# Transformer block: causal self-attention, cross-attention and feed-forward with layer norms

A Trainium2 kernel in raw Bass, and a series of changes to it. Each change is traced through the code, then its result is given.

Activations stay in `xs`, and queries and keys are split into three bf16 parts, written to DRAM and loaded back as 96 stacked rows of `q_stack` and `k_self` or `k_ctx`, 16 rows to each (query part, key part) pair. For each of eight groups of four heads the tensor engine first computes scores for the row maxima; GpSimd splits the negated maxima into three parts, which the sync queue loads as rows 96 to 98 of `q_stack`. `score` then multiplies all 99 rows, ScalarE takes the exponential into one of three slots of `probs`, and `product` sums values and ones through `v_group` into PSUM. Self-attention and cross-attention run the same code with the semaphore sets `S1` and `S2`, each engine walking the list `a.pe`. Every order between engines comes from explicit semaphore counts, and several tensors share the SBUF bytes of `stacks` and `arena_p`.

## The inputs

The reference program's inputs, by name, type and shape:

~~~text
x: float32 [2, 1024, 256]
ctx_1024: float32 [2, 77, 256]
L0_xattn_Wq_s: float32 [16, 256, 16]
L0_xattn_bq_s: float32 [16, 16]
L0_xattn_Wk_s: float32 [16, 256, 16]
L0_xattn_bk_s: float32 [16, 16]
L0_xattn_Wv_s: float32 [16, 256, 16]
L0_xattn_bv_s: float32 [16, 16]
L0_xattn_W1: float32 [256, 256]
L0_xattn_b1: float32 [256]
L0_xattn_g1: float32 [256]
L0_xattn_be1: float32 [256]
L0_xattn_Wq_c: float32 [16, 256, 16]
L0_xattn_bq_c: float32 [16, 16]
L0_xattn_Wk_c: float32 [16, 256, 16]
L0_xattn_bk_c: float32 [16, 16]
L0_xattn_Wv_c: float32 [16, 256, 16]
L0_xattn_bv_c: float32 [16, 16]
L0_xattn_W2: float32 [256, 256]
L0_xattn_b2: float32 [256]
L0_xattn_g2: float32 [256]
L0_xattn_be2: float32 [256]
L0_xattn_g3: float32 [256]
L0_xattn_be3: float32 [256]
L0_xattn_Wf1: float32 [256, 1024]
L0_xattn_bf1: float32 [1024]
L0_xattn_Wf2: float32 [1024, 256]
L0_xattn_bf2: float32 [256]
~~~

## The kernel

This version passes the check below. Parts that the changes do not touch are left out, as marked.

~~~python
from contextlib import ExitStack
import concourse.bass as bass
from concourse import mybir
ALU = mybir.AluOpType
ACT = mybir.ActivationFunctionType
AX = mybir.AxisListType
F32 = mybir.dt.float32
F32R = mybir.dt.float32r
BF16 = mybir.dt.bfloat16
P = 128
B, T, C, H, D = 2, 1024, 256, 16, 16
S_CTX = 77
FF = 4 * C
EPS = 1e-5
HI, LO = 0, 1
PASSES = [(HI, HI), (HI, LO), (LO, HI)]
KC = C // P
CHUNK = 512
CT = CHUNK // P
NCH = B * T // CHUNK
TILES = T // P
GH = 4
NG = B * H // GH
GW = GH * D
PARTS = 3
QP = [0, 0, 0, 1, 1, 2]
KP = [0, 1, 2, 0, 1, 0]
ROWS = D * len(QP)
Q_RUNS = [(0, 0, 3), (3, 1, 2), (5, 2, 1)]
K_RUNS = [(0, 0, 3), (3, 0, 2), (5, 0, 1)]
ROWS_S = ROWS + PARTS
SCALE = float(D) ** 0.5
NEG = -1e30
BANK = 512
M_BANKS = 3
S_BANKS = 3
P_SLOTS = 3
BQ_S, BK_S, BQ_C, BK_C, G1, BE1, G2, BE2, G3, BE3, BF1 = 0, 2, 4, 6, 8, 10, 12, 14, 16, 18, 20
NCOLS = 20 + FF // P
# ... lines 40 to 130 left out
    def first_unit(self, ui):
        return sum(u[0] < ui for u in self.units)
    def pieces_to(self, step):
        g, ui = divmod(step, self.n_steps)
        return self.n_pieces * g + sum(p[0] <= ui for p in self.pieces)
    def unit_width(self, u):
        ui, _, k = self.units[u]
        return min(BANK, self.steps[ui][1] - k * BANK)
    def unit_index(self, g, ui):
        return g * len(self.units) + self.first_unit(ui)
    def behind(self, what, g, u):
        lag, unit = self.moves[what]
        return g - lag if g >= lag and u == unit else None
    def left(self, what):
        return range(NG - self.moves[what][0], NG)
    def step_end(self, g, u):
        ui = self.units[u][0]
        return ui if u + 1 == len(self.units) or self.units[u + 1][0] != ui else None
    def probs_slot(self, g, ui):
        return (self.n_steps * g + ui + (not self.causal)) % P_SLOTS
SELF = Attention(True, T, buffers=3, lead=1.35, gap=0.12, rows=[(6.8, 6.9, 7.15), (7.3, 7.4, 7.6)])
CROSS = Attention(False, S_CTX, buffers=5, lead=2.3, gap=0.5, rows=[(7.05, 7.15, 7.55), (7.6, 7.7, 7.99)])
ACT_NORMS = [0, 1, 2, 3, 2 * NCH, 2 * NCH + 1]
SELF_EARLY = [14, 18, 22, 26, 30, 36, 44]
CROSS_EARLY = [12, 16]
def at_least(eng, sem, value):
    if not isinstance(value, int) or value > 0:
        eng.wait_ge(sem, value)
def build(nc, x, w_qkv, w_ctx, w_mid, w_f1, w_f2, ctx_t, cols, rows, out):
    x_d = x.rearrange("b t c -> (b t) c").rearrange("(n p) c -> p n c", p=P)
    out_d = out.rearrange("b t c -> (b t) c").rearrange("(n p) c -> p n c", p=P)
    q_dram = nc.dram_tensor("q_parts", (PARTS, NG, GW, T), BF16).ap()
    k_dram = nc.dram_tensor("k_parts", (PARTS, NG, GW, T), BF16).ap()
    qc_dram = nc.dram_tensor("qc_parts", (PARTS, NG, GW, T), BF16).ap()
    recip_dram = nc.dram_tensor("recip_rows", (2, NG // 2, 2 * GH, T), F32).ap()
    kc_dram = nc.dram_tensor("kc_parts", (PARTS, NG, GW, S_CTX), BF16).ap()
    with ExitStack() as ctx:
        def sb(name, shape, dt=F32):
            return ctx.enter_context(nc.sbuf_tensor(name, shape, dt))
        def sem(name):
            return ctx.enter_context(nc.semaphore(name))
# ... lines 172 to 187 left out
        with ExitStack() as self_only:
            arena_v = self_only.enter_context(nc.sbuf_tensor("arena_v", [P, NG * TILES * GW], F32))
# ... lines 190 to 202 left out
        neg_r = sb("neg_r", [P, GH * TILES])
        shift = sb("shift", [P, PARTS, GH * TILES], BF16)
        shift_t = sb("shift_t", [PARTS * GH * TILES, P], BF16)
        parts = sb("parts", [P, 4, PARTS, CHUNK], BF16)
        stats = sb("stats", [P, CT, 6])
        mean_var = sb("mean_var", [P, 2, CT, 2])
        veps = sb("veps", [P, 2, CT])
        rstd = sb("rstd", [P, 2, CT])
        neg_mean = sb("neg_mean", [P, 2, CT])
        xn = sb("xn", [P, 2, CT, C])
        with ExitStack() as attention_only:
            stacks = attention_only.enter_context(nc.sbuf_tensor("stacks", [ROWS_S, 6, GH, T], BF16))
            arena_p = attention_only.enter_context(nc.sbuf_tensor("arena_p", [P, P_SLOTS * GH * T], F32))
        q_stack = stacks[:, 0:5, :, :]
        k_self = stacks[:, 3:6, :, :]
        k_ctx = stacks[:, 5, :, :].rearrange("p h t -> p (h t)")[:, 0:NG * GH * S_CTX]\
            .rearrange("p (g h t) -> p g h t", g=NG, h=GH)
        probs = arena_p[:, :].rearrange("p (s h t) -> p s h t", s=P_SLOTS, h=GH)
        wf2r = sb("wf2r", [P, 2, FF // P, C], F32R)
        hid_r = sb("hid_r", [P, 2, FF // P, CHUNK], F32R)
        xn_r = sb("xn_r", [P, 2, 2, KC, CHUNK], F32R)
        sb("scratch_place", [P, 4 * 1024])
        wqkv_r = sb("wqkv_r", [P, 2, KC, 3 * C], F32R)
        at = [4 * 1024]
        def scratch(*shape):
            n = 1
            for s in shape:
                n *= s
            a = arena_p[:, at[0]:at[0] + n]
            at[0] += n
            names = "abcd"[:len(shape)]
            if len(shape) == 1:
# ... lines 235 to 240 left out
        ps = ctx.enter_context(nc.psum_tensor("ps", [P, 8, 512], F32))
        acc = ps[:, 6:8, :].rearrange("p b (j c) -> p (b j) c", c=C)
        out_region = ps[:, 6:8, :].rearrange("p b n -> p (b n)")
        def m_bank(use):
            return ps[:, S_BANKS + use % M_BANKS, :]
# ... lines 246 to 290 left out
        U_KC, U_QC, U_H = 4 * NCH, 4 * NCH + 2, 4 * NCH + 2 + 2 * NCH
# ... lines 292 to 307 left out
        def parts_landed(u):
            return 16 * sum(2 if U_KC <= v < U_QC else 1 for v in range(u % 4, u + 1, 4))
        def unit_bank(u):
            if u < U_KC:
                return (2, 6, 7, 2)[u % 4]
            return (2, 6)[u % 2] if u < U_H else 2 + u % 4
# ... lines 314 to 328 left out
        def _(sp):
# ... lines 330 to 332 left out
            for n in range(1, NCH):
                sp.dma_start(xs[:, n * CT:(n + 1) * CT, :], x_d[:, n * CT:(n + 1) * CT, :]).then_inc(x_in[n], 16)
                if n == 1:
                    sp.dma_start(row[:, :, :], rows.rearrange("(o r) c -> o r c", o=1).to_broadcast([P, 5, C]))\
                        .then_inc(row_in, 16)
            sp.dma_start(wctx[:, :, :], w_ctx.rearrange("(k p) n -> p k n", p=P)).then_inc(ctx_in, 16)
            sp.dma_start(ctxt[:, :, :], ctx_t.rearrange("(k p) n -> p k n", p=P)).then_inc(ctx_in, 16)
            sp.dma_start(wmid[:, :, :], w_mid.rearrange("(k p) n -> p k n", p=P)).then_inc(mid_in, 16)
            def store_parts(u):
                width, _, dsts = split_unit(u)
                sp.wait_ge(split_p, u + 1)
                for dst, c0, w in dsts:
                    sp.dma_start(dst, parts[:, u % 4, :, c0:c0 + w]).then_inc(parts_out[u % 4], 16)
            def load_blocks(src, dst, which, gs, arrived, lo=0, hi=None, blks=range(len(QP))):
                for blk in blks:
                    r0, n = next((b * D + blk - b, n) for b, _, n in Q_RUNS if b <= blk < b + n)
                    sp.dma_start(dst[r0:r0 + (D - 1) * n + 1:n, :, lo:hi],
                                 src[which[blk], gs, :, lo:hi].rearrange("g (d h) t -> d g h t", d=D))\
                        .then_inc(arrived, 16)
            def load_half(half):
                lo, hi = half * CHUNK, (half + 1) * CHUNK
                arrived = S1.q_in[0] if half else half_in
                for slot in range(2):
                    sp.wait_ge(parts_out[slot], parts_landed(4 * half + slot))
                load_blocks(q_dram, q_stack[:, 0, :, :], QP, slice(0, 1), arrived, lo, hi)
                load_blocks(k_dram, k_self[:, 0, :, :], KP, slice(0, 1), arrived, lo, hi)
            def load_run(src, dst, g, arrived, blk, part, n, same):
                rows_of = src[part:part + (1 if same else n), g, :, :].rearrange("p (d h) t -> d p (h t)", d=D)
                sp.dma_start(dst[blk * D:(blk + n) * D, :, :].rearrange("p h t -> p (h t)"),
                             rows_of.to_broadcast([D, n, GH * T]) if same else rows_of).then_inc(arrived, 16)
            def load_stacks(a, s, g, runs=range(2 * len(Q_RUNS))):
                par = g % a.nb
                at_least(sp, s.scores, len(a.units) * (g - a.nb + 1))
                for n in runs:
                    if n < len(Q_RUNS):
                        load_run(q_dram if a.causal else qc_dram, q_stack[0:ROWS, par, :, :], g, s.q_in[par],
                                 *Q_RUNS[n], True)
                    elif a.causal:
                        load_run(k_dram, k_self[0:ROWS, par, :, :], g, s.q_in[par], *K_RUNS[n - len(Q_RUNS)], False)
            def attention(a, s, lo, hi=None):
                def load_shift(g):
                    sp.wait_ge(s.max_read, a.use_at["shift", g] + 1)
                    for k in range(PARTS):
                        n = GH * TILES
                        dst = q_stack[ROWS + k:ROWS + k + 1, g % a.nb, :, :]
                        sp.dma_start(dst.rearrange("o h (i t) -> o (h i) t", t=P), shift_t[k * n:(k + 1) * n, :])\
                            .then_inc(s.shift_in[g % a.nb], 16)
                def store_recips(g):
                    if g % 2 == 0:
                        return
                    sp.wait_ge(s.recips_done, g // 2 + 1)
                    dst = recip_dram[0 if a.causal else 1, g // 2]
                    sp.dma_start(dst.rearrange("h (s c) -> (h s) c", c=sums.shape[1]), sums[:, :])\
                        .then_inc(s.recips_stored, 16)
                def spread_recips(g):
                    if g % 2 == 0:
                        return
                    dst = recip_dram[0 if a.causal else 1, g // 2]
                    sp.wait_ge(s.recips_stored, 16 * (g // 2 + 1))
                    at_least(sp, s.heads_done, g // 2)
                    sp.dma_start(recips[:, :], dst.rearrange("h (o t) -> h o t", o=1).to_broadcast([2 * GH, D, T]))\
                        .then_inc(s.recips_in, 16)
                for op, *what in a.pe[lo:hi]:
                    if op == "m" and a.uses[what[0]][0] == "shift":
                        load_shift(a.uses[what[0]][1])
                    if op == "score" and a.behind("packed", *what) is not None:
                        pack_sums(sp, a, s, a.behind("packed", *what))
                        pack_heads(sp, a, s, a.behind("packed", *what))
                    if op == "score" and a.behind("stored", *what) is not None:
                        store_recips(a.behind("stored", *what))
                    if op == "score" and a.behind("spread", *what) is not None:
                        spread_recips(a.behind("spread", *what))
                    if a.causal and op == "score" and what[0] == NG - 1 and a.step_end(*what) == 1:
                        sp.wait_ge(S1.v_set, NG)
                        sp.dma_start(wf1, w_f1.rearrange("(k p) n -> p k n", p=P)).then_inc(ff_in, 16)
                        sp.dma_start(wf2, w_f2.rearrange("(k p) n -> p k n", p=P)).then_inc(ff_in, 16)
                    if op == "score" and what[0] and what[1] in a.load_at:
                        blk = a.load_at.index(what[1])
                        if what[0] - 1 + a.nb < NG:
                            load_stacks(a, s, what[0] - 1 + a.nb, [blk])
                        if a.causal and what[0] == NG - 2:
                            sp.wait_ge(S1.scores, len(a.units) * (NG - 2))
                            load_blocks(kc_dram, k_ctx.rearrange("p g h t -> p (g h) t"), KP, slice(0, NG), S2.k_in,
                                        blks=[blk])
                if hi is None:
                    if not a.causal:
                        pack_sums(sp, a, s, NG - 2)
                        pack_heads(sp, a, s, NG - 2)
                    pack_heads(sp, a, s, NG - 1)
                    for g in range(NG):
                        if g in a.left("stored"):
                            store_recips(g)
                        if g in a.left("spread"):
                            spread_recips(g)
            def wait_parts(units):
                for slot in range(4):
                    sp.wait_ge(parts_out[slot], parts_landed(max(u for u in range(units) if u % 4 == slot)))
            for u in range(U_QC):
                if u in (NCH, 2 * NCH):
# ... lines 432 to 436 left out
            load_stacks(SELF, S1, 2)
            wait_parts(U_QC)
            attention(SELF, S1, 0)
            for n in range(NCH):
# ... lines 441 to 444 left out
                if n == 1:
                    wait_parts(U_QC + NCH)
                if n >= 1 and n < NCH - 1:
                    load_stacks(CROSS, S2, 2 * n - 2)
# ... lines 449 to 452 left out
            for n in range(NCH):
                for half in range(2):
                    sp.wait_ge(acc_read, 2 * a_at["f", n] + half + 1)
                    t0 = n * CT + 2 * half
                    sp.dma_start(out_d[:, t0:t0 + 2, :], xs[:, t0:t0 + 2, :]).then_inc(out_done, 16)
            sp.wait_ge(out_done, 16 * 2 * NCH)
        @block.gpsimd
        def _(pool):
            c = [0]
            def made(ins, n=1):
                ins.then_inc(consts, 1)
                c[0] += 1
            made(pool.memset(identf[:, :], 0.0))
            made(pool.memset(identb[:, :], 0.0))
            made(pool.memset(maskb[:, :], 0.0))
            made(pool.memset(neghalf[:, :], -0.5))
            pool.wait_ge(consts, 4)
            for m in (identf, identb):
                made(pool.affine_select(out=m[:, :], in_=m[:, :], compare_op=ALU.not_equal, fill=1.0, base=0,
# ... lines 472 to 489 left out
            def add_bias(k):
                n = k % NCH
                r = (B1, B2, BF2)[k // NCH]
                pool.wait_ge(ln_done, CT * (k + 1))
                if k == 0:
                    pool.wait_ge(row_in, 16)
                for j in range(CT):
                    xt = xs[:, n * CT + j, :]
                    ins = pool.tensor_tensor(xt, xt, row[:, r, :], ALU.add)
                ins.then_inc(bias_added, 1)
            def third_parts(*units):
                for u in units:
                    width, _, _ = split_unit(u)
                    p = parts[:, u % 4, :, 0:width]
                    pool.wait_ge(split_b, u + 1)
                    pool.tensor_tensor(p[:, 2, :], rest[:, u % 4, 0:width], p[:, 1, :], ALU.subtract)\
                        .then_inc(split_p, 1)
            def weight_halves(high, low, w, done):
                pool.tensor_copy(high, w).then_inc(done, 1)
                pool.wait_ge(done, 1)
                pool.tensor_tensor(low, w, high, ALU.subtract).then_inc(done, 1)
            def attention(a, s, lo=0, hi=None):
                def set_v(g):
                    pool.wait_ge(acc_read, 2 * a_at["v", 1 + 2 * (g // (NG // B))] + 2 if a.causal
                                 else 2 * a_at["vc", 0] + 2)
                    if a.causal:
                        at_least(pool, s.pv, a.n_pieces * (g - 1))
                        src = v_self[:, g, :, :].rearrange("p i (h d) -> p i h d", d=D)
                        dst = v_group[:, g % 2, :, :, 0::2]
                    else:
                        src = v_ctx[:, :, :].rearrange("p g (h d) -> p g h d", d=D)
                        dst = v_group[0:S_CTX, 0, :, :, 0::2]
                    pool.tensor_copy(dst, src).then_inc(s.v_set, 1)
                def split_shift(g):
                    pool.wait_ge(s.maxima, g + 1)
                    m = max_a[:, g % 2, :, :].rearrange("p h i -> p (h i)")
                    base = 5 * g
                    pool.tensor_scalar(neg_m[:, :], m, -1.0, None, ALU.mult).then_inc(s.shift_step, 1)
                    pool.wait_ge(s.shift_step, base + 1)
                    pool.tensor_copy(shift[:, 0, :], neg_m[:, :]).then_inc(s.shift_step, 1)
                    pool.wait_ge(s.shift_step, base + 2)
                    pool.tensor_tensor(neg_r[:, :], neg_m[:, :], shift[:, 0, :], ALU.subtract)\
                        .then_inc(s.shift_step, 1)
                    pool.wait_ge(s.shift_step, base + 3)
                    pool.tensor_copy(shift[:, 1, :], neg_r[:, :]).then_inc(s.shift_step, 1)
                    pool.wait_ge(s.shift_step, base + 4)
                    pool.tensor_tensor(shift[:, 2, :], neg_r[:, :], shift[:, 1, :], ALU.subtract)\
                        .then_inc(s.shift_step, 1)
                def mask(g, ui):
                    pool.wait_ge(s.exps, a.unit_index(g, ui + 1))
                    for i, q0, w, off in a.steps[ui][0]:
                        blk = probs[:, a.probs_slot(g, ui), :, off:off + P]
                        pool.affine_select(out=blk, in_=blk, compare_op=ALU.is_ge, fill=0.0, base=0,
                                           pattern=[[0, GH], [1, P]], channel_multiplier=-1).then_inc(s.masked, 1)
                if lo == 0:
                    set_v(0)
                for op, *what in a.pe[lo:hi]:
                    if op == "m" and a.uses[what[0]] == ("chunk", a.uses[what[0]][1], len(a.chunks) - 1):
                        g = a.uses[what[0]][1]
                        split_shift(g)
                        if not a.causal and g in (NG - 5, NG - 4):
                            add_bias(NCH + 2 + g - (NG - 5))
                        if not a.causal and g == NG - 1:
                            pool.wait_ge(ff_in, 32)
                            weight_halves(*wf1r, wf1, wf1_halves)
                    if op == "norm":
                        ln_root((NCH if a.causal else 2 * NCH) + what[0])
                    if op == "score" and a.causal and a.step_end(*what) is not None:
                        mask(what[0], a.step_end(*what))
                        if a.step_end(*what) == 0 and what[0] + 1 < NG:
                            set_v(what[0] + 1)
            made(pool.memset(v_group[:, :, :, :, 1::2], 1.0))
            def low_half(k):
                for kc in range(KC):
                    pool.wait_ge(tp_read, 2 * k + kc + 1)
                    pool.tensor_tensor(xn_r[:, LO, k % 2, kc, :], xn_t[:, k % 2, kc, :], xn_r[:, HI, k % 2, kc, :],
                                       ALU.subtract).then_inc(xn_low_a, 1)
# ... lines 567 to 570 left out
            low_half(1)
            add_bias(0)
            third_parts(*range(0, 4))
            low_half(2)
            ln_root(3)
            add_bias(1)
            third_parts(*range(4, 8))
            low_half(3)
            add_bias(2)
            third_parts(*range(8, 12))
            add_bias(3)
            pool.wait_ge(bias_added, NCH)
            made(pool.memset(k_self[ROWS:ROWS_S, :, :, :], 1.0))
            pool.wait_ge(consts, 9)
            third_parts(*range(12, U_QC))
            attention(SELF, S1)
            add_bias(NCH)
            add_bias(NCH + 1)
            third_parts(*range(U_QC, U_QC + 4))
            ln_root(NCH + 2)
            ln_root(NCH + 3)
            third_parts(U_QC + 4, U_QC + 5)
            attention(CROSS, S2, 0, CROSS_EARLY[1])
            third_parts(U_QC + 6, U_QC + 7)
            attention(CROSS, S2, CROSS_EARLY[1])
            pool.wait_ge(S2.pv, CROSS.n_pieces * NG)
            pool.wait_ge(xn_low, KC)
            weight_halves(wf2r[:, HI], wf2r[:, LO], wf2, wf2_halves)
            add_bias(2 * NCH)
            add_bias(2 * NCH + 1)
            for k in range(2 * NCH + 2, 3 * NCH):
# ... lines 602 to 604 left out
        def _(act):
            def copy_norm(k):
                i, p = k, k % 2
                gcol, bcol = ((G1, BE1), (G2, BE2), (G3, BE3))[k // NCH]
                for kc in range(KC):
                    act.wait_ge(tp_full, 2 * i + kc + 1)
                    if kc == 0 and 2 <= k < NCH:
                        act.wait_ge(acc_full, 2 * a_at["v", k - 2] + 2)
                    if kc == 0 and NCH + 2 <= k < 2 * NCH:
                        act.wait_ge(ring_full, U_QC + 2 * (k - NCH - 2) + 2)
                    if kc == 0 and 2 * NCH + 2 <= k:
                        act.wait_ge(ring_full, U_H + 8 * (k - 2 * NCH - 2) + 8)
# ... lines 617 to 633 left out
            def second_part(u):
                width, _, _ = split_unit(u)
                act.wait_ge(split_v, u + 1)
                nc.scalar.activation(parts[:, u % 4, 1, 0:width], rest[:, u % 4, 0:width], ACT.Copy)\
                    .then_inc(split_b, 1)
# ... lines 639 to 644 left out
            def attention(a, s):
                def exp(g, u):
                    ui, h, k = a.units[u]
                    unit, width = len(a.units) * g + u, a.unit_width(u)
                    if u == 0 or a.units[u - 1][0] != ui:
                        step = a.n_steps * g + ui
                        if step >= P_SLOTS:
                            act.wait_ge(s.pv, a.pieces_to(step - P_SLOTS))
                    act.wait_ge(s.scores, unit + 1)
                    nc.scalar.activation(probs[0:a.kp, a.probs_slot(g, ui), h, k * BANK:k * BANK + width],
                                         ps[0:a.kp, unit % S_BANKS, 0:width], ACT.Exp, scale=SCALE)\
                        .then_inc(s.exps, 1)
                def copy_out(g, n):
                    act.wait_ge(s.pv, a.n_pieces * g + (n + 1) * a.n_pieces // a.n_copies)
                    if n == 0:
                        at_least(act, s.sums_in[g % 2], 16 * (g // 2))
                        at_least(act, s.heads_in[g % 2], 16 * (g // 2))
                    w = T // a.n_copies
                    nc.scalar.activation(out_t[:, g % 2, n * w:(n + 1) * w], out_region[:, n * w:(n + 1) * w],
                                         ACT.Copy).then_inc(s.out_copied, 1)
                for op, *what in a.pe:
                    if op == "norm" and not a.causal and what[0] == 0:
                        apply_norm(2 * NCH)
                    if op == "score":
                        exp(*what)
                    if op == "score" and a.causal and a.step_end(*what) == 0 and what[0]:
                        copy_out(what[0] - 1, 0)
                    if op == "score" and not a.causal and what[1] % GH == GH - 1 and what[0]:
                        copy_out(what[0] - 1, what[1] // GH)
                if not a.causal:
                    copy_norm(2 * NCH)
                for n in range(a.n_copies):
                    copy_out(NG - 1, n)
                pack_sums(act, a, s, NG - 1)
# ... lines 679 to 729 left out
        def _(pe):
# ... lines 731 to 739 left out
            def ring_free(u):
# ... lines 741 to 751 left out
                elif u < U_H:
                    n, hh = divmod(u - U_QC, 2)
                    if hh and n >= 2:
                        pe.wait_ge(acc_read, 2 * a_at["w", 2 * NCH - 1] + 1)
                    if n:
                        pe.wait_ge(split_v, u - 1)
                elif u - 4 >= U_H:
                    pe.wait_ge(hid_done, u - 4 - U_H + 1)
            def project(u, k, weights, rhs, width, n_terms=KC):
                ring_free(u)
                for t in range(n_terms):
                    ins = nc.tensor.matmul(ps[:, unit_bank(u), 0:width], weights(t), rhs(t),
                                           start=(t == 0), stop=(t == n_terms - 1))
                ins.then_inc(ring_full, 1)
            def rows_product(key, lhs_t, rhs, n_k):
                i = a_at[key]
                for half in range(2):
# ... lines 769 to 771 left out
                    if half == 0 and key == ("w", NCH + 2):
                        pe.wait_ge(split_v, U_QC + 4)
                    for j in (2 * half, 2 * half + 1):
                        for k in range(n_k):
                            ins = nc.tensor.matmul(acc[:, j, :], lhs_t(k, j), rhs(k), start=(k == 0),
                                                   stop=(k == n_k - 1))
                    ins.then_inc(acc_full, 1)
            def qkv(n):
                p = n % 2
# ... lines 781 to 794 left out
            def context():
# ... lines 796 to 800 left out
                pe.wait_ge(acc_read, 2 * i)
                pe.wait_ge(split_v, U_QC)
                for b in range(B):
                    for kc in range(KC):
                        ins = nc.tensor.matmul(acc[0:S_CTX, 2 * b, :], ctxt[:, kc, b * S_CTX:(b + 1) * S_CTX],
                                               wctx[:, kc, C:2 * C], start=(kc == 0), stop=(kc == KC - 1))
                    ins.then_inc(acc_full, 1)
            def attention(a, s, lo, hi=None):
                def k_rows(n, g, h, lo, hi):
                    return (k_self[0:n, g % a.nb, h, lo:hi] if a.causal else k_ctx[0:n, g, h, lo:hi])
                def chunk(use, g, c):
# ... lines 812 to 814 left out
                    elif c == (a.late_chunk if g == 0 else 0):
                        n_loads = len(Q_RUNS) * (1 + a.causal) * (g // a.nb + 1)
                        if a.causal and g % a.nb == 0:
                            n_loads += 2 * (len(QP) - len(Q_RUNS))
                        pe.wait_ge(s.q_in[g % a.nb], 16 * n_loads)
                        if g == 0 and not a.causal:
                            pe.wait_ge(s.k_in, 16 * len(KP))
# ... lines 822 to 831 left out
                def shift_rows(use, g):
                    pe.wait_ge(s.shift_step, 5 * (g + 1))
                    dst = m_bank(use).bitcast(BF16)[0:PARTS * GH * TILES, 0:P]
                    return nc.tensor.transpose(dst, shift[:, :, :].rearrange("p a b -> p (a b)"), identb[:, :])
                def rows(use, n, half):
                    pe.wait_ge(s.heads_done, KC)
                    if a.causal and n == 0:
                        pe.wait_ge(mid_in, 16)
                    w0 = W1 if a.causal else W2
                    for j in range(2):
                        t0 = n * CHUNK + (2 * half + j) * P
                        for kc in range(KC):
                            ins = nc.tensor.matmul(m_bank(use)[:, j * C:(j + 1) * C], heads_out[:, kc, t0:t0 + P],
                                                   wmid[:, kc, w0:w0 + C], start=(kc == 0), stop=(kc == KC - 1))
                    return ins
                def score(g, u):
                    ui, h, k = a.units[u]
                    unit = len(a.units) * g + u
                    if u == 0:
                        pe.wait_ge(s.shift_in[g % a.nb], 16 * PARTS * (g // a.nb + 1))
                    at_least(pe, s.exps, unit - S_BANKS + 1)
                    for i, q0, w, off in a.steps[ui][0]:
                        lo, hi = max(off, k * BANK), min(off + w, (k + 1) * BANK)
                        if lo < hi:
                            keys = min(P, a.keys - i * P)
                            ins = nc.tensor.matmul(ps[0:keys, unit % S_BANKS, lo - k * BANK:hi - k * BANK],
                                                   k_rows(ROWS_S, g, h, i * P, i * P + keys),
                                                   q_stack[:, g % a.nb, h, q0 + lo - off:q0 + hi - off],
                                                   start=True, stop=True)
                    ins.then_inc(s.scores, 1)
                def product(g, n):
                    ui, parts_of = a.pieces[n]
                    tiles = a.steps[ui][0]
                    if a.causal:
                        masked = [tiles[m][0] for m, bank in parts_of if tiles[m][1] // BANK == bank]
                        pe.wait_ge(s.exps, a.unit_index(g, ui + 1))
                        if masked:
                            pe.wait_ge(s.masked, a.kt * g + masked[-1] + 1)
                    else:
                        pe.wait_ge(s.exps, len(a.units) * g + GH * (n + 1))
                    if ui == 0:
                        pe.wait_ge(s.v_set, g + 1 if a.causal else 1)
                        at_least(pe, s.out_copied, g if a.causal else a.n_copies * (g - 1) + n + 1)
                    slot = a.probs_slot(g, ui)
                    for m, bank in parts_of:
                        i, q0, w, off = tiles[m]
                        lo, hi = max(q0, BANK * bank), BANK * (bank + 1)
                        last = i == a.kt - 1 or a.causal and bank == 0 and i == 3
                        for h in range(GH):
                            v = v_group[0:a.kp, g % 2, i, h, :] if a.causal else v_group[0:a.kp, 0, g, h, :]
                            o = off + lo - q0
                            ins = nc.tensor.matmul(out_region[32 * h:32 * h + 32, lo:hi], v,
                                                   probs[0:a.kp, slot, h, o:o + hi - lo],
                                                   start=(i == 0), stop=last, skip_group_check=True)
                    ins.then_inc(s.pv, 1)
                for op, *what in a.pe[lo:hi]:
                    if op == "score":
                        score(*what)
                    elif op == "product":
                        product(*what)
                    elif op == "m":
                        use = what[0]
                        kind, *of = a.uses[use]
                        at_least(pe, s.max_read, use - M_BANKS + 1)
                        {"chunk": chunk, "shift": shift_rows, "rows": rows}[kind](use, *of)\
                            .then_inc(s.max_full, 1)
            pe.wait_ge(consts, 7)
            for k in range(NCH):
                turn_norm(k)
# ... lines 901 to 906 left out
            attention(SELF, S1, SELF_EARLY[5], SELF_EARLY[6])
            pe.wait_ge(split_v, U_QC)
            pe.wait_ge(acc_read, 2 * a_at["vc", 0] + 2)
            pe.wait_ge(consts, 9)
            attention(SELF, S1, SELF_EARLY[6])
            pe.wait_ge(S1.max_read, len(SELF.uses))
            pe.wait_ge(S1.exps, NG * len(SELF.units))
            def heads_product(k, s, w0):
                b, t0 = k % NCH // 2, k % 2 * CHUNK
# ... lines 916 to 925 left out
            turn_norm(NCH + 1)
            pe.wait_ge(S1.out_copied, SELF.n_copies * NG)
            qc(0)
            qc(1)
# ... lines 930 to 952 left out
            def hidden(n):
                k = 2 * NCH + n
                pe.wait_ge(xn_low, KC * (n + 1))
                for f in range(FF // P):
# ... lines 957 to 959 left out
                    for i, (kc, hw, hx) in enumerate(terms):
                        ins = nc.tensor.matmul(ps[:, 2 + u % 4, :], wf1r[hw][:, kc, f * P:(f + 1) * P],
                                               xn_r[:, hx, k % 2, kc, :], start=(i == 0),
                                               stop=(i == len(terms) - 1))
                    ins.then_inc(ring_full, 1)
            for n in range(NCH):
                hidden(n)
# ... lines 967 to 972 left out
        def _(dve):
            def ln_sums(k):
# ... lines 975 to 977 left out
                for j in range(CT):
                    nc.vector.bn_stats(stats[:, j, :], xs[:, n * CT + j, :]).then_inc(ln_stats, 1)
                dve.wait_ge(ln_stats, CT * (k + 1))
                for j in range(CT):
                    ins = nc.vector.bn_aggr(mean_var[:, p, j, :], stats[:, j, :])
                ins.then_inc(ln_var, 1)
            def ln_apply(k):
                n, p = k % NCH, k % 2
                dve.wait_ge(ln_rstd, k + 1)
                if 2 <= k < NCH or NCH + 2 <= k < 2 * NCH or 2 * NCH + 2 <= k:
                    dve.wait_ge(tp_full, 2 * (k - 2) + 2)
                for j in range(CT):
                    nc.vector.tensor_scalar(xn[:, p, j, :], xs[:, n * CT + j, :], mean_var[:, p, j, 0:1],
                                            rstd[:, p, j:j + 1], ALU.subtract, ALU.mult).then_inc(ln_done, 1)
            def split(u):
                width, c, _ = split_unit(u)
                dve.wait_ge(split_a, u + 1)
                at_least(dve, split_p, u - 3)
                nc.vector.scalar_tensor_tensor(rest[:, u % 4, 0:width], ps[:, unit_bank(u), 0:width],
                                               col[:, c:c + 1], parts[:, u % 4, 0, 0:width], ALU.add, ALU.subtract)\
                    .then_inc(split_v, 1)
            def add_v(n):
                b, i0 = n // 2, (n % 2) * CT
                for half in range(2):
                    dve.wait_ge(acc_full, 2 * a_at["v", n] + half + 1)
                    for j in (2 * half, 2 * half + 1):
                        dst = v_self[:, 4 * b:4 * b + 4, i0 + j, :]
                        ins = nc.vector.tensor_tensor(dst, acc[:, j, :].rearrange("p (g c) -> p g c", g=4),
                                                      row[:, BV_S, :].rearrange("p (g c) -> p g c", g=4), ALU.add)
                    ins.then_inc(acc_read, 1)
            def add_half(bank, n, half):
                xt = xs[:, n * CT + 2 * half:n * CT + 2 * half + 2, :]
                return nc.vector.tensor_tensor(xt, bank, xt, ALU.add)
            def add_rows(key, n, bias_k):
                i = a_at[key]
                dve.wait_ge(bias_added, bias_k + 1)
                for half in range(2):
                    dve.wait_ge(acc_full, 2 * i + half + 1)
                    add_half(acc[:, 2 * half:2 * half + 2, :], n, half).then_inc(acc_read, 1)
                dve.wait_ge(acc_read, 2 * i + 2)
            def attention(a, s, lo, hi=None):
                def chunk(use, g, c):
                    t, h0, nh, s0, w = a.chunks[c]
                    p = g % 2
                    if c == 0:
                        at_least(dve, s.shift_step, 5 * (g - 2) + 1)
                        at_least(dve, s.maxima, g - 1)
                    dst = max_b[:, p, h0:h0 + nh, t - 4:t - 3] if s0 else max_a[:, p, h0:h0 + nh, t:t + 1]
                    nc.vector.tensor_reduce(dst, m_bank(use)[:, 0:nh * w].rearrange("p (h w) -> p h w", h=nh),
                                            AX.X, ALU.max).then_inc(s.max_read, 1)
                    if c + 1 == len(a.chunks):
                        dve.wait_ge(s.max_read, use + 1)
                        late = max_a[:, p, :, 4:8]
                        nc.vector.tensor_tensor(late, late, max_b[:, p, :, :] if a.causal else late, ALU.max)\
                            .then_inc(s.maxima, 1)
                def shift_rows(use, g):
                    if g:
                        dve.wait_ge(s.shift_in[(g - 1) % a.nb], 16 * PARTS * ((g - 1) // a.nb + 1))
                    src = m_bank(use).bitcast(BF16)[0:PARTS * GH * TILES, 0:P]
                    nc.vector.tensor_copy(shift_t[:, :], src).then_inc(s.max_read, 1)
                def rows(use, n, half):
                    norm = (NCH if a.causal else 2 * NCH) + n
                    dve.wait_ge(bias_added, norm - NCH + 1)
                    add_half(m_bank(use).rearrange("p (j c) -> p j c", c=C), n, half).then_inc(s.max_read, 1)
                    if half:
                        dve.wait_ge(s.max_read, use + 1)
                        ln_sums(norm)
                def invert_sums(g):
                    if g % 2 == 0:
                        return
                    for p in range(2):
                        dve.wait_ge(s.sums_in[p], 16 * (g // 2 + 1))
                    nc.vector.reciprocal(sums[:, :], sums[:, :]).then_inc(s.recips_done, 1)
                def divide_heads(g):
                    if g % 2 == 0:
                        return
                    dve.wait_ge(s.recips_in, 16 * (g // 2 + 1))
                    for p in range(2):
                        dve.wait_ge(s.heads_in[p], 16 * (g // 2 + 1))
                    o = heads_out[:, g // 2, :]
                    nc.vector.tensor_tensor(o, o, recips[:, :], ALU.mult).then_inc(s.heads_done, 1)
                for op, *what in a.pe[lo:hi]:
                    if op == "score" and a.behind("inverted", *what) is not None:
                        invert_sums(a.behind("inverted", *what))
                    if op == "score" and a.behind("divided", *what) is not None:
                        divide_heads(a.behind("divided", *what))
                    if op == "norm" and a.causal:
                        ln_apply(NCH + what[0])
                    if op != "m":
                        continue
                    use = what[0]
                    kind, *of = a.uses[use]
                    dve.wait_ge(s.max_full, use + 1)
                    {"chunk": chunk, "shift": shift_rows, "rows": rows}[kind](use, *of)
                return invert_sums, divide_heads
            for n in range(3):
                dve.wait_ge(x_in[n], 16)
                ln_sums(n)
                if n == 0:
                    dve.wait_ge(wqkv_halves, 1)
                    nc.vector.tensor_tensor(wqkv_r[:, LO], wqkv, wqkv_r[:, HI], ALU.subtract)\
                        .then_inc(wqkv_halves, 1)
            dve.wait_ge(row_in, 16)
            for n in range(3):
                if n == 2:
# ... lines 1083 to 1086 left out
                if n == 0:
                    dve.wait_ge(x_in[3], 16)
                    ln_sums(3)
            attention(SELF, S1, SELF.late_chunk, SELF_EARLY[0])
# ... lines 1091 to 1097 left out
            for b in range(B):
                dve.wait_ge(acc_full, 2 * a_at["vc", 0] + b + 1)
                nc.vector.tensor_tensor(v_ctx[:, 4 * b:4 * b + 4, :],
                                        acc[0:S_CTX, 2 * b, :].rearrange("p (g c) -> p g c", g=4),
                                        row[0:S_CTX, BV_C, :].rearrange("p (g c) -> p g c", g=4), ALU.add)\
                    .then_inc(acc_read, 1)
            invert_sums, divide_heads = attention(SELF, S1, SELF_EARLY[5])
            dve.wait_ge(S1.pv, SELF.n_pieces * NG)
            invert_sums(NG - 1)
            for u in range(4):
# ... lines 1108 to 1119 left out
            def xn_low_half(n):
                k = 2 * NCH + n
                for kc in range(KC):
                    dve.wait_ge(tp_read, 2 * k + kc + 1)
                    nc.vector.tensor_tensor(xn_r[:, LO, k % 2, kc, :], xn_t[:, k % 2, kc, :],
                                            xn_r[:, HI, k % 2, kc, :], ALU.subtract).then_inc(xn_low, 1)
            def hidden_low_halves(n, fs):
                for f in fs:
                    u = n * (FF // P) + f
                    dve.wait_ge(hid_done, u + 1)
                    nc.vector.tensor_tensor(hid_r[:, LO, f, :], full[:, (U_H + u) % 2, :], hid_r[:, HI, f, :],
                                            ALU.subtract).then_inc(hid_low, 1)
# ... lines 1132 to 1150 left out
def kernel(x, ctx_1024, **w):
# ... lines 1152 to 1155 left out
    def flat(name):
        return w[name].transpose(1, 0, 2).reshape(C, H * D)
    def by_channel(a):
        return a.reshape(-1, NG // B, GH, D).transpose(0, 1, 3, 2).reshape(a.shape[0], H * D)
    def channel_cols(v):
        return v.reshape(-1, P).T
# ... lines 1162 to 1177 left out
    args = [nc.dram_tensor(f"in_{k}", v.shape, mybir.dt.from_np(v.dtype), kind="ExternalInput").ap()
            for k, v in arrays.items()]
    out = nc.dram_tensor("out", (B, T, C), F32, kind="ExternalOutput").ap()
# ... lines 1181 to 1184 left out
~~~

## The check

Each version is built for the chip and then run in the instruction-level simulator with its race detector on. The run must end, and the outputs must be finite and agree with the reference within bounds. A version can fail by a data race (a PSUM bank conflict among them), a semaphore race, a deadlock, NaN or inf, wrong values, a read of memory that it has not written, or a refusal by the build. The simulator fills memory that was never written with NaN and refuses most reads of bytes that still belong to an earlier tile.

## Change 1, to the kernel above

~~~diff
--- before.py
+++ after.py
@@ -215,8 +215,8 @@
             arena_p = attention_only.enter_context(nc.sbuf_tensor("arena_p", [P, P_SLOTS * GH * T], F32))
         q_stack = stacks[:, 0:5, :, :]
         k_self = stacks[:, 3:6, :, :]
-        k_ctx = stacks[:, 5, :, :].rearrange("p h t -> p (h t)")[:, 0:NG * GH * S_CTX]\
-            .rearrange("p (g h t) -> p g h t", g=NG, h=GH)
+        k_ctx_row = stacks[:, 5, :, :].rearrange("p h t -> p (h t)")
+        k_ctx = k_ctx_row[:, 0:NG * GH * S_CTX].rearrange("p (g h t) -> p g h t", g=NG, h=GH)
         probs = arena_p[:, :].rearrange("p (s h t) -> p s h t", s=P_SLOTS, h=GH)
         wf2r = sb("wf2r", [P, 2, FF // P, C], F32R)
         hid_r = sb("hid_r", [P, 2, FF // P, CHUNK], F32R)
@@ -517,6 +517,10 @@
                         src = v_self[:, g, :, :].rearrange("p i (h d) -> p i h d", d=D)
                         dst = v_group[:, g % 2, :, :, 0::2]
                     else:
+                        pool.wait_ge(split_p, U_QC + 6)
+                        pool.memset(v_group[64:P, 0, :, :, :], 0.0).then_inc(s.v_set, 1)
+                        pool.wait_ge(s.v_set, 1)
+                        pool.memset(v_group[0:S_CTX, 0, :, :, 1::2], 1.0).then_inc(s.v_set, 1)
                         src = v_ctx[:, :, :].rearrange("p g (h d) -> p g h d", d=D)
                         dst = v_group[0:S_CTX, 0, :, :, 0::2]
                     pool.tensor_copy(dst, src).then_inc(s.v_set, 1)
@@ -853,9 +857,10 @@
                     for i, q0, w, off in a.steps[ui][0]:
                         lo, hi = max(off, k * BANK), min(off + w, (k + 1) * BANK)
                         if lo < hi:
-                            keys = min(P, a.keys - i * P)
-                            ins = nc.tensor.matmul(ps[0:keys, unit % S_BANKS, lo - k * BANK:hi - k * BANK],
-                                                   k_rows(ROWS_S, g, h, i * P, i * P + keys),
+                            at = (g * GH + h) * S_CTX
+                            ins = nc.tensor.matmul(ps[:, unit % S_BANKS, lo - k * BANK:hi - k * BANK],
+                                                   k_rows(ROWS_S, g, h, i * P, (i + 1) * P) if a.causal
+                                                   else k_ctx_row[0:ROWS_S, at:at + P],
                                                    q_stack[:, g % a.nb, h, q0 + lo - off:q0 + hi - off],
                                                    start=True, stop=True)
                     ins.then_inc(s.scores, 1)
@@ -870,7 +875,7 @@
                     else:
                         pe.wait_ge(s.exps, len(a.units) * g + GH * (n + 1))
                     if ui == 0:
-                        pe.wait_ge(s.v_set, g + 1 if a.causal else 1)
+                        pe.wait_ge(s.v_set, g + 1 if a.causal else 3)
                         at_least(pe, s.out_copied, g if a.causal else a.n_copies * (g - 1) + n + 1)
                     slot = a.probs_slot(g, ui)
                     for m, bank in parts_of:
@@ -878,10 +883,10 @@
                         lo, hi = max(q0, BANK * bank), BANK * (bank + 1)
                         last = i == a.kt - 1 or a.causal and bank == 0 and i == 3
                         for h in range(GH):
-                            v = v_group[0:a.kp, g % 2, i, h, :] if a.causal else v_group[0:a.kp, 0, g, h, :]
+                            v = v_group[0:a.kp, g % 2, i, h, :] if a.causal else v_group[:, 0, g, h, :]
                             o = off + lo - q0
                             ins = nc.tensor.matmul(out_region[32 * h:32 * h + 32, lo:hi], v,
-                                                   probs[0:a.kp, slot, h, o:o + hi - lo],
+                                                   probs[:, slot, h, o:o + hi - lo],
                                                    start=(i == 0), stop=last, skip_group_check=True)
                     ins.then_inc(s.pv, 1)
                 for op, *what in a.pe[lo:hi]:
~~~

The change widens the cross-attention score and product matmuls to 128 keys, reading past each head's keys in `k_ctx_row`, and makes `set_v` zero `v_group[64:P]` before rewriting the ones. Two things are to be checked: whether every row of `probs` that `product` reads has been written with a finite value, and whether the `set_v` writes to `v_group` are ordered after its earlier readers.

In cross-attention `exp` still writes `probs[0:a.kp, ...]`, the 77 key rows, while `product` reads `probs[:, slot, h, o:o + hi - lo]`, all 128. In slot 2, rows 77 to 127 keep what self-attention left. Causal tile i spans 1024 - 128i queries, and `a.kt * g + masked[-1] + 1` counts tiles in index order, so filling rows of `T` columns in that order gives tiles 0, 1, 2, 3, 4+5 and 6+7: six steps. `probs_slot` thus gives slot 2 only steps 2 and 5, at most 768 columns.

`attention_only` closes before `wf2r` is allocated. `wf2r` and `hid_r` fill the 48 KiB of `stacks`, `xn_r` and `scratch_place` fill slots 0 and 1 of `arena_p`, and `wqkv_r` begins where slot 2 begins. Cross group 1 uses slot (1 + 1) % 3 = 2, and its second piece reads columns 512 to 1023. Columns 768 to 1023 of head 0 still belong to `wqkv_r`.

The `v_group` writes are ordered: `split_p` at `U_QC + 6` needs query units from `qc`, which follows `pe.wait_ge(S1.out_copied, SELF.n_copies * NG)`. The read of `probs` is refused.

Verdict: it reads memory that it has not written, or goes out of bounds.

Result: the version read memory that it had not written, or went out of bounds.

~~~text
RuntimeError: Attempt to read data for sbuf tensor arena_p (id: 38) accessed memory that's potentially conflicting with
  - wqkv_r (line 169, 
~~~

## Change 2, to the kernel above

This one passes the check and is taken as given; later changes start from it.

~~~diff
--- before.py
+++ after.py
@@ -215,8 +215,8 @@
             arena_p = attention_only.enter_context(nc.sbuf_tensor("arena_p", [P, P_SLOTS * GH * T], F32))
         q_stack = stacks[:, 0:5, :, :]
         k_self = stacks[:, 3:6, :, :]
-        k_ctx = stacks[:, 5, :, :].rearrange("p h t -> p (h t)")[:, 0:NG * GH * S_CTX]\
-            .rearrange("p (g h t) -> p g h t", g=NG, h=GH)
+        k_ctx_row = stacks[:, 5, :, :].rearrange("p h t -> p (h t)")
+        k_ctx = k_ctx_row[:, 0:NG * GH * S_CTX].rearrange("p (g h t) -> p g h t", g=NG, h=GH)
         probs = arena_p[:, :].rearrange("p (s h t) -> p s h t", s=P_SLOTS, h=GH)
         wf2r = sb("wf2r", [P, 2, FF // P, C], F32R)
         hid_r = sb("hid_r", [P, 2, FF // P, CHUNK], F32R)
@@ -517,6 +517,10 @@
                         src = v_self[:, g, :, :].rearrange("p i (h d) -> p i h d", d=D)
                         dst = v_group[:, g % 2, :, :, 0::2]
                     else:
+                        pool.wait_ge(split_p, U_QC + 6)
+                        pool.memset(v_group[64:P, 0, :, :, :], 0.0).then_inc(s.v_set, 1)
+                        pool.wait_ge(s.v_set, 1)
+                        pool.memset(v_group[0:S_CTX, 0, :, :, 1::2], 1.0).then_inc(s.v_set, 1)
                         src = v_ctx[:, :, :].rearrange("p g (h d) -> p g h d", d=D)
                         dst = v_group[0:S_CTX, 0, :, :, 0::2]
                     pool.tensor_copy(dst, src).then_inc(s.v_set, 1)
@@ -583,6 +587,10 @@
             made(pool.memset(k_self[ROWS:ROWS_S, :, :, :], 1.0))
             pool.wait_ge(consts, 9)
             third_parts(*range(12, U_QC))
+            pool.wait_ge(acc_full, 2 * a_at["v", NCH - 1] + 2)
+            pool.wait_ge(split_p, U_QC)
+            made(pool.memset(probs[64:P, 2, :, SELF.steps[2][1]:T], 0.0))
+            pool.wait_ge(consts, 10)
             attention(SELF, S1)
             add_bias(NCH)
             add_bias(NCH + 1)
@@ -853,9 +861,10 @@
                     for i, q0, w, off in a.steps[ui][0]:
                         lo, hi = max(off, k * BANK), min(off + w, (k + 1) * BANK)
                         if lo < hi:
-                            keys = min(P, a.keys - i * P)
-                            ins = nc.tensor.matmul(ps[0:keys, unit % S_BANKS, lo - k * BANK:hi - k * BANK],
-                                                   k_rows(ROWS_S, g, h, i * P, i * P + keys),
+                            at = (g * GH + h) * S_CTX
+                            ins = nc.tensor.matmul(ps[:, unit % S_BANKS, lo - k * BANK:hi - k * BANK],
+                                                   k_rows(ROWS_S, g, h, i * P, (i + 1) * P) if a.causal
+                                                   else k_ctx_row[0:ROWS_S, at:at + P],
                                                    q_stack[:, g % a.nb, h, q0 + lo - off:q0 + hi - off],
                                                    start=True, stop=True)
                     ins.then_inc(s.scores, 1)
@@ -870,7 +879,7 @@
                     else:
                         pe.wait_ge(s.exps, len(a.units) * g + GH * (n + 1))
                     if ui == 0:
-                        pe.wait_ge(s.v_set, g + 1 if a.causal else 1)
+                        pe.wait_ge(s.v_set, g + 1 if a.causal else 3)
                         at_least(pe, s.out_copied, g if a.causal else a.n_copies * (g - 1) + n + 1)
                     slot = a.probs_slot(g, ui)
                     for m, bank in parts_of:
@@ -878,10 +887,10 @@
                         lo, hi = max(q0, BANK * bank), BANK * (bank + 1)
                         last = i == a.kt - 1 or a.causal and bank == 0 and i == 3
                         for h in range(GH):
-                            v = v_group[0:a.kp, g % 2, i, h, :] if a.causal else v_group[0:a.kp, 0, g, h, :]
+                            v = v_group[0:a.kp, g % 2, i, h, :] if a.causal else v_group[:, 0, g, h, :]
                             o = off + lo - q0
                             ins = nc.tensor.matmul(out_region[32 * h:32 * h + 32, lo:hi], v,
-                                                   probs[0:a.kp, slot, h, o:o + hi - lo],
+                                                   probs[:, slot, h, o:o + hi - lo],
                                                    start=(i == 0), stop=last, skip_group_check=True)
                     ins.then_inc(s.pv, 1)
                 for op, *what in a.pe[lo:hi]:
~~~

## Change 3, on top of change 2

~~~diff
--- before.py
+++ after.py
@@ -345,8 +345,7 @@
                     sp.dma_start(dst, parts[:, u % 4, :, c0:c0 + w]).then_inc(parts_out[u % 4], 16)
             def load_blocks(src, dst, which, gs, arrived, lo=0, hi=None, blks=range(len(QP))):
                 for blk in blks:
-                    r0, n = next((b * D + blk - b, n) for b, _, n in Q_RUNS if b <= blk < b + n)
-                    sp.dma_start(dst[r0:r0 + (D - 1) * n + 1:n, :, lo:hi],
+                    sp.dma_start(dst[blk * D:(blk + 1) * D, :, lo:hi],
                                  src[which[blk], gs, :, lo:hi].rearrange("g (d h) t -> d g h t", d=D))\
                         .then_inc(arrived, 16)
             def load_half(half):
~~~

The change makes `load_blocks` write each block to `D` consecutive rows instead of interleaving the blocks of a run. Two things are to be checked: whether group 0 of self-attention has the same row order in `q_stack` and `k_self`, and whether the rows of `k_ctx` written by `load_blocks` pair with the rows of `q_stack` that `load_run` writes for cross-attention.

`load_half` calls `load_blocks` for `q_dram` and for `k_dram`, so in group 0 of self-attention row r of both operands now holds dimension r % 16 of parts `QP[r // 16]` and `KP[r // 16]`. A matmul sums over rows, and an order shared by both operands leaves the sum as it was. Groups that `load_run` loads on both sides share its order too. Self-attention holds.

For cross-attention `k_ctx` is filled by `load_blocks(kc_dram, ...)`, while `load_stacks` fills the queries by `load_run` from `qc_dram`. In run (0, 0, 3) `rows_of.to_broadcast([D, n, GH * T])` puts query dimension r // 3 in row r, for rows 0 to 47. The removed stride `n` put key dimension r // 3 there as well.

Now the key row holds dimension r % 16. Row 1 multiplies query dimension 0 by key dimension 1, row 3 multiplies dimension 1 by dimension 3; only rows 0, 23, 24 and 47 agree. Run (3, 1, 2) breaks likewise, with r - 48 halved against r % 16. All counts and bounds stay, so finite but wrong scores reach the cross-attention softmax.

Verdict: it gives wrong values.

Result: the version gave wrong values.

~~~text
output 0 (2, 1024, 256): relative error 9.409e-02 (under 2e-2 is asked for); farthest at (0, 90, 62): -2.3599812984466553 for -1.825775384902954
~~~

## Change 4, on top of change 2

~~~diff
--- before.py
+++ after.py
@@ -879,7 +879,7 @@
                     else:
                         pe.wait_ge(s.exps, len(a.units) * g + GH * (n + 1))
                     if ui == 0:
-                        pe.wait_ge(s.v_set, g + 1 if a.causal else 3)
+                        pe.wait_ge(s.v_set, g + 1 if a.causal else 1)
                         at_least(pe, s.out_copied, g if a.causal else a.n_copies * (g - 1) + n + 1)
                     slot = a.probs_slot(g, ui)
                     for m, bank in parts_of:
~~~

The change lowers the `v_set` count that the first cross-attention products wait for from 3 to 1. Two things are to be checked: whether the memset of ones and the `tensor_copy` into `v_group` are ordered before the first `product` reads them, and whether the chain behind `s.exps`, back through `shift_in` and `shift_step` to `split_shift`, starts after the last write of `set_v`.

`set_v(0)` of cross-attention adds to `S2.v_set` three times: the zero memset gives 1, the memset of ones and `tensor_copy(dst, src)` bring it to 3. The value 1 has one source, because `pool.wait_ge(s.v_set, 1)` holds the later two back. `product` waiting for 1 therefore covers only the zeros directly. It also waits for `s.exps` at 4, however; `exp(0, 0)` waits for `s.scores` at 1, and `score(0, 0)` waits for `s.shift_in[0]` at 48.

Those 48 come from `load_shift(0)`, which waits on `s.max_read` for the DVE copy into `shift_t`. That copy waits on `s.max_full` for PE's transpose, and the transpose waits for `s.shift_step` at 5, the fifth instruction of `split_shift(0)`. On Pool, `set_v(0)` stands before the loop that calls `split_shift`.

The Trainium skill's GPSIMD page says that each Q7 core starts an instruction after finishing its share of the one before, and that an instruction completes when all eight cores are done. The fifth completion therefore implies that every share of `tensor_copy` is done. Both writes precede the first `product`, and later products follow it on PE.

Verdict: it passes the check.

Result: the version passed the check.
